# A change to a kernel

A Trainium2 kernel in Tile for eight cores. Each change is traced through the code before it is run; then its result is given, and at the end why.

## The inputs

From the reference program:

~~~python
kernel_name = 'mk_seq_postln_d1_jaxref_r4_80aa3b'
~~~

The reference program's inputs, by name, type and shape, before any split over the cores:

~~~text
L0_attn_x: bfloat16 [8, 512, 256]
L0_attn_ln1_w: bfloat16 [256]
L0_attn_ln1_b: bfloat16 [256]
L0_attn_Wqk: bfloat16 [64, 256]
L0_attn_bqk: bfloat16 [64]
L0_attn_Wv: bfloat16 [512, 256]
L0_attn_bv: bfloat16 [512]
L0_attn_Wg: bfloat16 [512, 256]
L0_attn_bg: bfloat16 [512]
L0_attn_Wo: bfloat16 [256, 512]
L0_attn_bo: bfloat16 [256]
L0_attn_ln2_w: bfloat16 [256]
L0_attn_ln2_b: bfloat16 [256]
L0_attn_gamma: bfloat16 [4, 64]
L0_attn_beta: bfloat16 [4, 64]
L0_attn_pos_emb: bfloat16 [65]
L0_ffn_Wfc_s: bfloat16 [256, 1024]
L0_ffn_bfc_s: bfloat16 [1024]
L0_ffn_Wproj_s: bfloat16 [1024, 256]
L0_ffn_bproj_s: bfloat16 [256]
L0_ffn_Wr: bfloat16 [256, 8]
L0_ffn_Wfc: bfloat16 [8, 256, 1024]
L0_ffn_bfc: bfloat16 [8, 1024]
L0_ffn_Wproj: bfloat16 [8, 1024, 256]
L0_ffn_bproj: bfloat16 [8, 256]
~~~

## The kernel

This version passes the check below.

~~~python
import contextlib
import numpy as np
import ml_dtypes
import concourse.bass as bass
from concourse import mybir
from concourse.libnrt import PhysicalAddress, get_dma_mask_from_physical, logical_to_physical_core_id
AF = mybir.ActivationFunctionType
OP = mybir.AluOpType
BF = mybir.dt.bfloat16
F32 = mybir.dt.float32
F16 = mybir.dt.float16
U32 = mybir.dt.uint32
I32 = mybir.dt.int32
E = mybir.EngineType
def _route(arm, rank):
    dst = logical_to_physical_core_id(arm.logical - arm.logical % 8 + rank, arm.node_id_4, trn_type="TRN2")
    return PhysicalAddress.from_phys(dst), get_dma_mask_from_physical(arm.pa.phys, dst)
def _arrivals(arm):
    phys = [logical_to_physical_core_id(arm.logical - arm.logical % 8 + r, arm.node_id_4, trn_type="TRN2") for r in range(8)]
    return sum(bin(get_dma_mask_from_physical(p, phys[0])).count("1") for p in phys[1:])
def input_shard_spec():
    return {"L0_attn_x": (("core_a", "core_b", "hbm"), None, None)}
def _consts():
    P = 128
    r = np.arange(P)
    ident = np.eye(P, dtype=np.float32)
    swap = np.where(r < 64, r, 64 + (r - 64 + 32) % 64)
    perm = np.zeros((P, P), np.float32)
    perm[swap, r] = 1.0
    ff = (r[:, None] % 64 == r[None, :] % 64).astype(np.float32)
    flip = np.zeros((P, P), np.float32)
    flip[r, (r // 64) * 64 + 63 - r % 64] = 1.0
    ones = np.ones((P, P), np.float32)
    ut = (r[:, None] < r[None, :]).astype(np.float32)
    half = 32
    pos = np.arange(512, dtype=np.float32)
    inv = (np.float32(10000.0) ** (-np.arange(half, dtype=np.float32) / np.float32(half))).astype(np.float32)
    sinu = pos[:, None] * inv[None, :]
    sin, cos = np.sin(sinu).T, np.cos(sinu).T
    cs = np.concatenate([cos, cos, -sin, sin], 0)
    one0 = np.zeros((P, P), np.float32)
    one0[0] = 1.0
    cen = np.eye(256, dtype=np.float32) - np.float32(1 / 256)
    cen = np.concatenate([cen[:P], cen[P:]], 1)
    a = np.concatenate([ident, perm, cen], 1).astype(ml_dtypes.bfloat16)
    b = np.concatenate([ff, flip, cs, ones, ut, one0], 1).astype(ml_dtypes.bfloat16)
    iota2 = np.broadcast_to(np.arange(512)[None], (P, 512))
    iotat = np.broadcast_to(np.arange(256)[None], (P, 256))
    aux = np.zeros((P, 4, 4))
    aux[:, :, 0] = r[:, None] + 128 * (np.arange(4) % 2)[None]
    h = np.concatenate([iota2, iotat, aux.reshape(P, 16)], 1).astype(np.float16)
    iota8 = np.broadcast_to(np.arange(8)[None], (P, 8))
    slotid = r[:, None] + 128 * (np.arange(8) % 4)[None]
    f = np.concatenate([iota8, slotid], 1).astype(np.float32)
    return a, b, h, f
def kernel(tc, ins, outs):
    nc = tc.nc
    out = outs[0]
    I = {k.replace("L0_attn_", "").replace("L0_ffn_", "f_"): v for k, v in ins.items()}
    cd = [nc.inline_tensor(v, name=f"k_consts{i}") for i, v in enumerate(_consts())]
    rdram = nc.dram_tensor("k_rel", [1, 128], BF)
    V, S, G, T = nc.vector, nc.scalar, nc.gpsimd, nc.tensor
    def row2(ap):
        return ap.rearrange("(r c) -> r c", c=128)
    with (
        tc.sbuf_pool(name="w", bufs=1) as wp,
        tc.sbuf_pool(name="sb", bufs=2) as sb,
        tc.psum_pool(name="ps", bufs=1) as ps,
        contextlib.ExitStack() as es,
    ):
        def W(shape, dt, name):
            return wp.tile(shape, dt, name=name)
        def mm(shape=(128, 512), dt=F32):
            return ps.tile(list(shape), dt, name="mm", tag="mm", bufs=4)
        def tp(shape=(128, 1024), dt=BF):
            return ps.tile(list(shape), dt, name="tp", tag="tp", bufs=2)
        def ac(shape=(128, 2, 256), dt=F32):
            return ps.tile(list(shape), dt, name="ac", tag="ac", bufs=2)
        es.enter_context(tc.manual_schedule())
        vecA = W([32, 128], BF, "vecA")
        V.memset(vecA[:], 0.0)
        lnw = W([32, 128], BF, "lnw")
        V.memset(lnw[:], 0.0)
        S.preload_act_table_set("sqrt_and_others")
        eps = W([128, 1], F32, "eps")
        V.memset(eps[:], 1e-5)
        wu = W([128, 512], BF, "wu")
        V.memset(wu[:], 0.0)
        neghalf = W([128, 4], F32, "neghalf")
        G.memset(neghalf[:], -0.5)
        brow = W([128, 512], BF, "brow")
        G.memset(brow[:], 0.0)
        q, q2, q3 = nc.sync, nc.scalar, nc.gpsimd
        x = W([128, 4, 256], BF, "x")
        ca = W([128, 768], BF, "ca")
        pe = W([1, 65], BF, "pe")
        wqk = W([128, 256], BF, "wqk")
        wv = W([128, 4, 256], BF, "wv")
        wg = W([128, 4, 256], BF, "wg")
        wo = W([128, 2, 512], BF, "wo")
        w2 = W([128, 256], BF, "w2")
        cb = W([128, 1152], BF, "cb")
        xs = I["x"][0].rearrange("(c p) d -> p c d", p=128)
        q.dma_start(out=x[:, 0:2, :], in_=xs[:, 0:2, :])
        q2.dma_start(out=x[:, 2:4, :], in_=xs[:, 2:4, :])
        q.dma_start(out=ca[:], in_=cd[0][:, :])
        q2.dma_start(out=lnw[0:2], in_=row2(I["ln1_w"]))
        q2.dma_start(out=lnw[2:4], in_=row2(I["ln1_b"]))
        q3.dma_start(out=w2[:], in_=I["ln2_w"][None, :].to_broadcast([128, 256]))
        q3.dma_start(out=pe[:], in_=I["pos_emb"][None, :])
        q.dma_start(out=wqk[:], in_=bass.AP(tensor=I["Wqk"], offset=0, ap=[[0, 2], [256, 64], [1, 256]]))
        q2.dma_start(out=vecA[0:1, 0:64], in_=I["bqk"][None, :])
        q.dma_start(out=wo[:], in_=I["Wo"].rearrange("(c p) d -> p c d", p=128))
        q.dma_start(out=vecA[1:5, 0:64], in_=I["gamma"][:, :])
        q.dma_start(out=vecA[5:9, 0:64], in_=I["beta"][:, :])
        ident, perm, cen = ca[:, 0:128], ca[:, 128:256], ca[:, 256:768].rearrange("p (k d) -> p k d", k=2)
        q.dma_start(out=wv[:], in_=I["Wv"].rearrange("(c p) d -> p c d", p=128))
        q.dma_start(out=vecA[17:19], in_=row2(I["bo"]))
        q.dma_start(out=vecA[13:17], in_=row2(I["bg"]))
        q.dma_start(out=wg[:], in_=I["Wg"].rearrange("(c p) d -> p c d", p=128))
        bvb = W([128, 512], BF, "bvb")
        q.dma_start(out=bvb[:], in_=I["bv"][None, :].to_broadcast([128, 512]))
        q.dma_start(out=cb[:], in_=cd[1][:, :])
        ff, flip, cs = cb[:, 0:128], cb[:, 128:256], cb[:, 256:768]
        ones, ut, one0 = cb[:, 768:896], cb[:, 896:1024], cb[:, 1024:1152]
        b2 = W([128, 256], BF, "b2")
        rel = W([1, 128], BF, "rel")
        vecB = W([88, 128], BF, "vecB")
        late = [lambda: q.dma_start(out=b2[:], in_=I["ln2_b"][None, :].to_broadcast([128, 256]))]
        q.dma_start(out=vecB[64:72], in_=row2(I["f_bfc_s"]))
        q.dma_start(out=vecB[0:64], in_=I["f_bfc"].rearrange("e (r c) -> (e r) c", c=128))
        q.dma_start(out=vecB[72:88], in_=I["f_bproj"].rearrange("e (r c) -> (e r) c", c=128))
        bps = W([128, 256], BF, "bps")
        q.dma_start(out=bps[:], in_=I["f_bproj_s"][None, :].to_broadcast([128, 256]))
        wr = W([128, 2, 8], BF, "wr")
        late[0]()
        q.dma_start(out=wr[:], in_=I["f_Wr"].rearrange("(c p) e -> p c e", p=128))
        ch = W([128, 784], F16, "ch")
        cf = W([128, 16], F32, "cf")
        iota, iotat, aux = ch[:, 0:512], ch[:, 512:768], ch[:, 768:784].rearrange("p (c a) -> p c a", c=4)
        iota8, slotid = cf[:, 0:8], cf[:, 8:16]
        every = [W([128, 8, 512], BF, f"every{h}") for h in range(2)]
        vg = W([128, 8, 512], BF, "vg")
        xga = W([128, 2, 2, 768], BF, "xga")
        yTa = W([128, 2, 2, 768], BF, "yTa")
        yte = [W([128, 2, 512], BF, f"yte{i}") for i in range(3)]
        def bn(c, src, st, mv):
            V.bn_stats(st[:, c, :], src)
            V.bn_aggr(mv[:, c, :], st[:, c, :])
        def rstd(mv, cs_):
            n = cs_.stop - cs_.start
            rs = sb.tile([128, n], F32, name="rs", bufs=8)
            G.tensor_scalar(rs[:], mv[:, cs_, 1], 1e-5, None, OP.add)
            G.tensor_tensor(rs[:], rs[:], neghalf[:, 0:n], OP.pow)
            return rs
        def sd(mv, cs_):
            n = cs_.stop - cs_.start
            r = sb.tile([128, n], F32, name="sd", bufs=8)
            S.activation(r[:], mv[:, cs_, 1], AF.Sqrt, bias=eps[:])
            return r
        def recip(r):
            V.reciprocal(r[:], r[:])
            return r
        def transp(dst, blocks, idn, eng):
            t = tp()
            for n, b in enumerate(blocks):
                T.transpose(t[:, 128 * n : 128 * n + 128], b, ident if idn is None else idn)
            eng(dst, t[:, : 128 * len(blocks)])
        def flat(t):
            return t[:].rearrange("p a b -> p (a b)")
        def warm(n):
            p = mm()
            for _ in range(n):
                T.matmul(p[:], wu[:, 0:128], wu[:], start=True, stop=True)
        warm(10)
        st = W([128, 4, 6], F32, "st1")
        mv = W([128, 4, 2], F32, "mv1")
        xn = W([128, 4, 256], BF, "xn")
        sds = []
        for h in range(2):
            for c in (2 * h, 2 * h + 1):
                bn(c, x[:, c, :], st, mv)
            sds.append(sd(mv, slice(2 * h, 2 * h + 2)))
        S.preload_act_table_set("silu_and_others")
        G.tensor_copy(rel[:], pe[:, 32:33].to_broadcast([1, 128]))
        G.tensor_copy(rel[:, 63:96], pe[:, 0:33])
        G.tensor_copy(rel[:, 31:63], pe[:, 32:0:-1])
        hank = W([128, 64], BF, "hank")
        wfc, wpj = [], []
        srcs = [(I["f_Wfc_s"], I["f_Wproj_s"])] + [(I["f_Wfc"][e], I["f_Wproj"][e]) for e in range(8)]
        for e in range(9):
            a = W([128, 2, 1024], BF, f"wfc{e}")
            if e == 0:
                q.dma_start(out=rdram[0:1, 0:128], in_=rel[:, 0:128])
            q.dma_start(out=a[:], in_=srcs[e][0].rearrange("(c p) h -> p c h", p=128))
            if e == 0:
                q.dma_start(out=hank[:], in_=bass.AP(tensor=rdram, offset=0, ap=[[0, 2], [1, 64], [1, 64]]))
                q.dma_start(out=cf[:], in_=cd[3][:, :])
                q.dma_start(out=ch[:], in_=cd[2][:, :])
            b = W([128, 8, 256], BF, f"wpj{e}")
            q.dma_start(out=b[:], in_=srcs[e][1].rearrange("(c p) h -> p c h", p=128))
            wfc.append(a)
            wpj.append(b)
        woT, woW = W([128, 4, 256], BF, "woT"), W([128, 4, 256], BF, "woW")
        def wot(jj):
            p = mm((128, 2, 256))
            for j in (2 * jj, 2 * jj + 1):
                for k in range(2):
                    T.matmul(p[:, j % 2, :], wo[:, k, 128 * j : 128 * j + 128], cen[:, k, :], start=k == 0, stop=k == 1)
            return p
        wqkT = W([128, 2, 128], BF, "wqkT")
        xT = W([128, 2, 512], BF, "xT")
        xtp = [ac((128, 512), BF) for k in range(2)]
        def xnorm(c):
            V.tensor_scalar(xn[:, c, :], x[:, c, :], mv[:, c, 0:1], sds[c // 2][:, c % 2 : c % 2 + 1], OP.subtract, OP.mult)
            for k in range(2):
                T.transpose(xtp[k][:, 128 * c : 128 * c + 128], xn[:, c, 128 * k : 128 * k + 128], ident)
        cL = W([128, 32], F32, "cL")
        t = tp()
        T.transpose(t[:, 0:32], lnw[:], ident[0:32, 0:32])
        tq = tp()
        for k in range(2):
            T.transpose(tq[:, 128 * k : 128 * k + 128], wqk[:, 128 * k : 128 * k + 128], perm)
        recip(sds[0])
        xnorm(0)
        xnorm(1)
        recip(sds[1])
        warm(2)
        xnorm(2)
        xnorm(3)
        V.tensor_copy(cL[:], t[:, 0:32])
        V.tensor_copy(flat(wqkT), tq[:, 0:256])
        V.tensor_scalar(xT[:, 0, :], xtp[0][:], cL[:, 0:1], cL[:, 2:3], OP.mult, OP.add)
        V.tensor_copy(vecA[0:9, 64:96], vecA[0:9, 32:64])
        V.tensor_copy(vecA[0:9, 96:128], vecA[0:9, 0:32])
        S.activation(xT[:, 1, :], xtp[1][:], AF.Identity, scale=cL[:, 1:2], bias=cL[:, 3:4])
        wop = [wot(0)]
        u_ps = ac((128, 512))
        for k in range(2):
            T.matmul(u_ps[:], wqkT[:, k, :], xT[:, k, :], start=k == 0, stop=k == 1)
        cA = W([128, 32], F32, "cA")
        t = tp()
        T.transpose(t[:, 0:32], vecA[:], ident[0:32, 0:32])
        V.tensor_copy(cA[:], t[:, 0:32])
        wvT = W([128, 2, 512], BF, "wvT")
        transp(flat(wvT), [wv[:, j, 128 * k : 128 * k + 128] for k in range(2) for j in range(4)], None, V.tensor_copy)
        u = W([128, 512], BF, "u")
        S.activation(u[:], u_ps[:], AF.Silu, bias=cA[:, 0:1])
        wgT = W([128, 2, 512], BF, "wgT")
        transp(flat(wgT), [wg[:, j, 128 * k : 128 * k + 128] for k in range(2) for j in range(4)], None, S.copy)
        bob = W([128, 2], BF, "bob")
        G.tensor_copy(bob[:], cA[:, 17:19])
        TT = {}
        def head(h, eng=V):
            tt = W([128, 512], BF, f"T{h}")
            eng.tensor_scalar(tt[:], u[:], cA[:, 1 + h : 2 + h], cA[:, 5 + h : 6 + h], OP.mult, OP.add)
            eng.tensor_tensor(tt[:], tt[:], cs, OP.mult)
            TT[h] = tt
        v = vg[:, 0:4, :]
        gT = vg[:, 4:8, :]
        def val(c):
            p = mm()
            for k in range(2):
                T.matmul(p[:], xT[:, k, 128 * c : 128 * c + 128], wvT[:, k, :], start=k == 0, stop=k == 1)
            return p
        def val2(c, p):
            vb = sb.tile([128, 512], F32, name="vb")
            V.tensor_tensor(vb[:], p[:], bvb[:], OP.add)
            S.activation(v[:, c, :], vb[:], AF.Silu)
        def gate(j):
            p = mm()
            for k in range(2):
                T.matmul(p[:], wgT[:, k, 128 * j : 128 * j + 128], xT[:, k, :], start=k == 0, stop=k == 1)
            S.activation(gT[:, j, :], p[:], AF.Silu, bias=cA[:, 13 + j : 14 + j])
        head(2)
        head(1, G)
        bias = W([128, 128], F32, "bias")
        G.memset(bias[:], -1e30)
        vp = [val(0), val(1)]
        kf = W([128, 512], BF, "kf")
        kfp = ac((128, 512))
        T.matmul(kfp[:], ff, TT[2][:], start=True, stop=True)
        S.copy(kf[:], kfp[:])
        val2(0, vp[0])
        head(3)
        S.copy(woT[:, 0:2, :], wop[0][:])
        wop.append(wot(1))
        bop = tp((128, 256), F32)
        for k in range(2):
            T.matmul(bop[0:1, :], bob[:, k : k + 1], cen[:, k, :], start=k == 0, stop=k == 1)
        S.copy(brow[0:1, 0:256], bop[0:1, :])
        G.tensor_tensor(brow[0:1, 256:512], brow[0:1, 0:256], w2[0:1, :], OP.mult)
        vp.append(val(2))
        lk = W([128, 4, 128], BF, "lk")
        aos = {}
        def ln_bias(c, pool):
            aos[c] = pool((128, 256), F32)
            T.matmul(aos[c][:], one0, brow[:, 0:256], start=True, stop=False)
        p = mm()
        for c in range(4):
            s_ = slice(128 * c, 128 * c + 128)
            T.matmul(p[:, s_], TT[3][:, s_], ff, start=True, stop=True)
        val2(1, vp[1])
        S.copy(flat(lk), p[:])
        vp.append(val(3))
        ln_bias(0, ac)
        ln_bias(1, ac)
        head(0)
        S.copy(woT[:, 2:4, :], wop[1][:])
        w2b = w2[:, None, :].to_broadcast([128, 2, 256])
        G.tensor_tensor(woW[:, 0:2, :], woT[:, 0:2, :], w2b, OP.mult)
        G.tensor_tensor(woW[:, 2:4, :], woT[:, 2:4, :], w2b, OP.mult)
        val2(2, vp[2])
        val2(3, vp[3])
        gate(0)
        bp = tp((128, 64), F32)
        T.matmul(bp[:], flip, hank[:], start=True, stop=True)
        V.tensor_copy(bias[0:64, 0:64], bp[0:64])
        V.tensor_copy(bias[64:128, 64:128], bp[64:128])
        p = mm()
        for c in range(4):
            s_ = slice(128 * c, 128 * c + 128)
            T.matmul(p[:, s_], kf[:, s_], TT[0][:, s_], start=True, stop=True)
        z = W([128, 4, 128], F32, "z")
        V.scalar_tensor_tensor(z[:], p[:].rearrange("p (a b) -> p a b", a=4), 1.0 / 64, bias[:, None, :].to_broadcast([128, 4, 128]), OP.mult, OP.add)
        at = W([128, 4, 128], BF, "at")
        V.scalar_tensor_tensor(at[:], z[:], 0.0, z[:], OP.max, OP.mult)
        gate(1)
        kvp = mm()
        for c in range(4):
            T.matmul(kvp[:], lk[:, c, :], v[:, c, :], start=c == 0, stop=c == 3)
        kv = W([128, 512], BF, "kv")
        S.mul(kv[:], kvp[:], 1.0 / 512)
        gate(2)
        gate(3)
        t = tp()
        T.transpose(t[:, 0:88], vecB[:], ident[0:88, 0:88])
        cB = W([128, 88], F32, "cB")
        S.copy(cB[:], t[:, 0:88])
        S.preload_act_table_set("sqrt_and_others")
        gd = W([128, 4, 512], BF, "gd")
        def attend(h):
            s_ = slice(256 * h, 256 * h + 256)
            for jj in range(2):
                p = mm((128, 2, 256))
                for i in range(2):
                    j = 2 * jj + i
                    T.matmul(p[:, i, :], kv[:, 128 * j : 128 * j + 128], TT[1][:, s_], start=True, stop=False)
                    for c in range(2):
                        T.matmul(p[:, i, 128 * c : 128 * c + 128], v[:, 2 * h + c, 128 * j : 128 * j + 128], at[:, 2 * h + c, :], start=False, stop=c == 1)
                V.tensor_tensor(gd[:, 2 * jj : 2 * jj + 2, s_], p[:], gT[:, 2 * jj : 2 * jj + 2, s_], OP.mult)
        xb = W([128, 4, 256], F32, "xb")
        G.tensor_tensor(xb[:], x[:], b2[:, None, :].to_broadcast([128, 4, 256]), OP.add)
        G.memset(xga[:, :, :, 512:768], 0.0)
        for t in yte:
            G.memset(t[:], 0.0)
        x2 = wv
        x2T = wvT
        y1 = W([128, 4, 256], F32, "y1")
        sq = W([128, 256], F32, "sq")
        mv2 = W([128, 4, 2], F32, "mv2")
        st3, mv3 = W([128, 4, 6], F32, "st3"), W([128, 4, 2], F32, "mv3")
        rsq, rs3, aoc = [None] * 4, [None] * 2, [None] * 4
        def outproj(c):
            for j in range(4):
                T.matmul(aos[c][:], gd[:, j, 128 * c : 128 * c + 128], woT[:, j, :], start=False, stop=j == 3)
            S.activation(sq[:], aos[c][:], AF.Square, scale=1.0 / 16, accum_out=mv2[:, c, 1:2])
            rsq[c] = sd(mv2, slice(c, c + 1))
        def weighted(c, pool):
            ao = aoc[c] = pool((128, 256), F32)
            T.matmul(ao[:], one0, brow[:, 256:512], start=True, stop=False)
            for j in range(4):
                T.matmul(ao[:], gd[:, j, 128 * c : 128 * c + 128], woW[:, j, :], start=False, stop=j == 3)
        def resid1(c):
            recip(rsq[c])
            V.scalar_tensor_tensor(y1[:, c, :], aoc[c][:], rsq[c][:], xb[:, c, :], OP.mult, OP.add)
        def aggr(h):
            for c in (2 * h, 2 * h + 1):
                V.bn_aggr(mv3[:, c, :], st3[:, c, :])
            rs3[h] = sd(mv3, slice(2 * h, 2 * h + 2))
        def norm(c):
            V.tensor_scalar(x2[:, c, :], y1[:, c, :], mv3[:, c, 0:1], rs3[c // 2][:, c % 2 : c % 2 + 1], OP.subtract, OP.mult)
        def x2t(h):
            t = tp((128, 2, 256))
            for i in range(2):
                for k in range(2):
                    T.transpose(t[:, k, 128 * i : 128 * i + 128], x2[:, 2 * h + i, 128 * k : 128 * k + 128], ident)
            return t
        def x2t_copy(h, t, eng=V.tensor_copy):
            eng(x2T[:, :, 256 * h : 256 * h + 256], t[:])
        def norm_act(h):
            recip(rs3[h])
            nb = sb.tile([128, 2], F32, name="nb")
            V.scalar_tensor_tensor(nb[:], mv3[:, 2 * h : 2 * h + 2, 0], -1.0, rs3[h][:], OP.mult, OP.mult)
            for c in (2 * h, 2 * h + 1):
                S.activation(x2[:, c, :], y1[:, c, :], AF.Identity, scale=rs3[h][:, c % 2 : c % 2 + 1], bias=nb[:, c % 2 : c % 2 + 1])
        hs = every[0]
        def logits(h):
            for c in (2 * h, 2 * h + 1):
                for k in range(2):
                    T.matmul(lg[h][:, c % 2, :], x2T[:, k, 128 * c : 128 * c + 128], wr[:, k, :], start=k == 0, stop=k == 1)
        def shared_fc(j, h):
            s_ = slice(0, 512) if h == 2 else slice(256 * h, 256 * h + 256)
            p = mm((128, s_.stop - s_.start))
            for k in range(2):
                T.matmul(p[:], wfc[0][:, k, 128 * j : 128 * j + 128], x2T[:, k, s_], start=k == 0, stop=k == 1)
            S.activation(hs[:, j, s_], p[:], AF.Gelu_apprx_tanh, bias=cB[:, 64 + j : 65 + j])
        attend(0)
        attend(1)
        for c in (0, 1):
            outproj(c)
            weighted(c, tp)
            resid1(c)
            V.bn_stats(st3[:, c, :], y1[:, c, :])
        for c in (2, 3):
            ln_bias(c, mm)
            outproj(c)
        aggr(0)
        for c in (2, 3):
            weighted(c, mm)
        warm(4)
        norm_act(0)
        resid1(2)
        resid1(3)
        V.bn_stats(st3[:, 2, :], y1[:, 2, :])
        V.bn_stats(st3[:, 3, :], y1[:, 3, :])
        aggr(1)
        S.preload_act_table_set("gelu_apprx_tanh_and_others")
        lg = [ac((128, 2, 8)) for h in range(2)]
        x2t_copy(0, x2t(0))
        warm(2)
        recip(rs3[1])
        norm(2)
        norm(3)
        logits(0)
        shared_fc(0, 0)
        shared_fc(1, 0)
        x2b = x
        G.tensor_tensor(x2b[:], x2[:], bps[:, None, :].to_broadcast([128, 4, 256]), OP.add)
        mx = W([128, 4, 8], F32, "mx")
        mi = W([128, 4, 8], U32, "mi")
        def top(h):
            for c in (2 * h, 2 * h + 1):
                V.max(mx[:, c, :], lg[h][:, c % 2, :])
            for c in (2 * h, 2 * h + 1):
                V.max_index(mi[:, c, :], mx[:, c, :], lg[h][:, c % 2, :])
        xt1 = x2t(1)
        shared_fc(2, 0)
        shared_fc(3, 0)
        top(0)
        x2t_copy(1, xt1)
        logits(1)
        top(1)
        for j in range(4, 6):
            shared_fc(j, 2)
        ef = W([128, 4, 2], F32, "ef")
        V.tensor_copy(ef[:], mi[:, :, 0:2])
        i8 = iota8[:, None, None, :].to_broadcast([128, 4, 2, 8])
        eb = ef[:, :, :, None].to_broadcast([128, 4, 2, 8])
        mk = W([128, 2, 4, 2, 8], BF, "mk")
        V.tensor_tensor(mk[:, 0], i8, eb, OP.is_equal)
        V.tensor_tensor(mk[:, 1], i8, eb, OP.is_gt)
        sel = W([128, 2, 4, 8], BF, "sel")
        mkf = mk[:].rearrange("p t c i e -> p (t c) i e")
        V.tensor_tensor(sel[:].rearrange("p t c e -> p (t c) e"), mkf[:, :, 0, :], mkf[:, :, 1, :], OP.add)
        d = W([128, 4], F32, "d")
        V.tensor_tensor(d[:], mx[:, :, 0], mx[:, :, 1], OP.subtract)
        th = W([128, 4], F32, "th")
        S.activation(th[:], d[:], AF.Tanh, scale=0.5)
        rk = tp((128, 8, 8), F32)
        for c in range(4):
            o = 4 * (c // 2)
            T.matmul(rk[:, o : o + 3, :], ones, sel[:, 1, c, None, :].to_broadcast([128, 3, 8]), start=c == 0, stop=False, skip_group_check=True)
        for c in range(4):
            o, i = 4 * (c // 2), c % 2
            T.matmul(rk[:, o + 1 + i, :], ut, sel[:, 0, c, :], start=False, stop=False, skip_group_check=True)
            n = 2 - i
            T.matmul(rk[:, o + 2 + i : o + 4, :], ones, sel[:, 0, c, None, :].to_broadcast([128, n, 8]), start=False, stop=c == 3, skip_group_check=True)
        rk4 = rk[:].rearrange("p (h a) e -> p h a e", h=2)
        tmp = W([128, 4, 2, 8], F32, "tmp")
        for h in range(2):
            V.tensor_tensor(tmp[:, 2 * h : 2 * h + 2], mk[:, 0, 2 * h : 2 * h + 2], rk4[:, h, 1:3, None, :].to_broadcast([128, 2, 2, 8]), OP.mult)
        sl = W([128, 4, 2], F32, "sl")
        V.tensor_reduce(sl[:], tmp[:], axis=mybir.AxisListType.X, op=OP.add)
        G.tensor_copy(aux[:, :, 1], sl[:, :, 0])
        G.tensor_copy(aux[:, :, 2], th[:])
        G.tensor_scalar(aux[:, :, 3], th[:], -0.5, 0.5, OP.mult, OP.add)
        Pm = every[1][:].rearrange("p (c a) f -> p c (a f)", a=2).bitcast(F16)
        pa = [sb.tile([128, 512], F16, name="pa", bufs=4) for c in range(4)]
        for j in range(6, 8):
            shared_fc(j, 2)
        for j in range(4):
            shared_fc(j, 1)
        cnt = W([1, 34], I32, "cnt")
        tot = W([1, 8], F32, "tot")
        def regs(a, b, engines, lo, hi, why):
            _, vv = nc.values_load_multi_w_load_instructions(cnt[0:1, a:b], engines=engines, min_val=lo, max_val=hi, skip_runtime_bounds_check_because=why)
            return list(vv)
        pairs = "counts of at most 512 tokens, clamped to at least 1 on the device"
        first = "counts of at most 256 tokens"
        start = "sums of the counts of at most 512 pairs"
        rest = "the last expert has at most 256 of a half's 512 pairs, so its slots start at 256 or later"
        eng_of = {E.PE: T, E.Activation: S, E.DVE: V}
        def shapes(engine):
            eng = eng_of[engine]
            vals = regs(0, 4, (engine,), 1, 512, pairs) + regs(4, 8, (engine,), 1, 512, pairs)
            for e in range(8):
                eng.move_shape([eng.shape_register(e)], [[(1, vals[e])]])
        def onehot(c, i):
            V.tensor_scalar((Pm[:, c, 0:512] if i else pa[c][:]), iota, sl[:, c, i : i + 1], None, OP.is_equal)
        onehot(0, 0)
        onehot(0, 1)
        V.tensor_copy(tot[:], rk[0:1, 3, :])
        V.tensor_copy(cnt[:, 8:16], rk[0:1, 3, :])
        V.tensor_tensor(tot[:], tot[:], rk[0:1, 7, :], OP.add)
        V.tensor_copy(cnt[:, 16:24], rk[0:1, 0, :])
        V.tensor_copy(cnt[:, 24:32], rk[0:1, 4, :])
        V.tensor_scalar(cnt[:, 0:8], tot[:], 1.0, None, OP.max)
        V.tensor_scalar(cnt[:, 32:34], rk4[0:1, :, 0, 7], -256.0, None, OP.add)
        shapes(E.Activation)
        for c in range(4):
            if c < 3:
                onehot(c + 1, 0)
            V.tensor_tensor(Pm[:, c, 0:512], Pm[:, c, 0:512], pa[c][:], OP.add)
            if c < 3:
                onehot(c + 1, 1)
        acc = [ac() for h in range(2)]
        for h in range(2):
            T.matmul(acc[h][:], ident, x2b[:, h::2, :], start=True, stop=False, skip_group_check=True)
        def shared_proj(c):
            for j in range(8):
                yield T.matmul(acc[c % 2][:, c // 2, :], hs[:, j, 128 * c : 128 * c + 128], wpj[0][:, j, :], start=False, stop=False, skip_group_check=True)
        filler = (m for c in range(4) for m in shared_proj(c))
        for _ in range(8):
            next(filler)
        gp = [[mm() for k in range(2)] for h in range(2)]
        for h in range(2):
            for c in (2 * h, 2 * h + 1):
                for k in range(2):
                    T.matmul(gp[h][k][:], x2[:, c, 128 * k : 128 * k + 128], Pm[:, c, 0:512], start=c % 2 == 0, stop=c % 2 == 1)
        for _ in range(8):
            next(filler)
        shapes(E.PE)
        dve = (E.DVE,)
        n0s = regs(8, 12, dve, 0, 256, first)
        off = [regs(16, 20, dve, 0, 512, start), regs(24, 28, dve, 0, 512, start)]
        for k in range(2):
            S.copy(xga[:, k, 0, 0:512], gp[0][k][:])
        for k in range(2):
            (S.copy if k else V.tensor_copy)(xga[:, k, 1, 0:512], gp[1][k][:])
        tc.no_sync_barrier()
        ax_ps = tp((128, 8, 4), F32)
        for b in range(8):
            for c in (2 * (b // 4), 2 * (b // 4) + 1):
                T.matmul(ax_ps[:, b, :], Pm[:, c, 128 * (b % 4) : 128 * (b % 4) + 128], aux[:, c, :], start=c % 2 == 0, stop=c % 2 == 1)
        ax = W([128, 8, 4], F32, "ax")
        xge, hTs, pp = [None] * 8, [None] * 8, [None] * 8
        def part(buf, e, h):
            return (buf[:, :, h, 256:768] if e == 7 else buf[:, :, h, :])[:, :, bass.ds(off[h][e], 256)]
        def fetch(e):
            t = xge[e] = sb.tile([128, 2, 512], BF, name="xge", bufs=3)
            V.tensor_copy(t[:, :, 0:256], part(xga, e, 0))
            V.tensor_copy(t[:, :, bass.ds(n0s[e], 256)], part(xga, e, 1))
        def fc(e, j):
            pr, ar = T.shape_register(e), S.shape_register(e)
            if j == 0:
                hTs[e] = sb.tile([128, 8, 512], BF, name="hT")
            p = mm()
            for k in range(2):
                T.matmul(p[:].shape_from_register(pr), wfc[1 + e][:, k, 128 * j : 128 * j + 128], xge[e][:, k, 0:512].shape_from_register(pr), start=k == 0, stop=k == 1)
            S.activation(hTs[e][:, j, :].shape_from_register(ar), p[:].shape_from_register(ar), AF.Gelu_apprx_tanh, bias=cB[:, 8 * e + j : 8 * e + j + 1])
        def proj(e, j, ks=(0, 1)):
            pr = T.shape_register(e)
            if pp[e] is None:
                pp[e] = [(mm if e == 7 else tp)((128, 512), F32) for k in range(2)]
            for k in ks:
                T.matmul(pp[e][k][:].shape_from_register(pr), wpj[1 + e][:, j, 128 * k : 128 * k + 128], hTs[e][:, j, :].shape_from_register(pr), start=j == 0, stop=j == 7)
        def collect(e):
            dr, ar = V.shape_register(e), S.shape_register(e)
            dst = yte[e % 3]
            for k in range(2):
                b = cB[:, 72 + 2 * e + k : 73 + 2 * e + k]
                if e == 7 and k:
                    S.activation(dst[:, k, 0:512].shape_from_register(ar), pp[e][k][:].shape_from_register(ar), AF.Identity, bias=b)
                else:
                    V.tensor_scalar(dst[:, k, 0:512].shape_from_register(dr), pp[e][k][:].shape_from_register(dr), b, None, OP.add)
            V.tensor_copy(part(yTa, e, 0), dst[:, :, 0:256])
            V.tensor_copy(part(yTa, e, 1), dst[:, :, bass.ds(n0s[e], 256)])
        fetch(0)
        V.tensor_copy(ax[:], ax_ps[:])
        gt = W([128, 8], F32, "gt")
        V.tensor_tensor(gt[:], ax[:, :, 1], slotid, OP.is_equal)
        V.tensor_tensor(gt[:], gt[:], ax[:, :, 2], OP.mult)
        V.tensor_tensor(gt[:], gt[:], ax[:, :, 3], OP.add)
        Gm = vg
        fetch(1)
        fetch(2)
        shapes(E.DVE)
        n0s += regs(12, 16, dve, 0, 256, first)
        off[0] += regs(20, 23, dve, 0, 512, start)
        off[1] += regs(28, 31, dve, 0, 512, start)
        last_off = regs(32, 34, dve, 0, 256, rest)
        off[0].append(last_off[0])
        off[1].append(last_off[1])
        for j in range(8):
            fc(0, j)
            for _ in range(2):
                next(filler, None)
        def expert(e):
            for j in range(12):
                if e < 7 and j < 8:
                    fc(e + 1, j)
                if j > 3:
                    proj(e, j - 4)
                if e == 0:
                    next(filler, None)
            G.tensor_scalar(Gm[:, e, 0:256], iotat, ax[:, e, 0:1], gt[:, e : e + 1], OP.is_equal, OP.mult)
            if e == 6:
                S.preload_act_table_set("sqrt_and_others")
            collect(e)
            if e + 3 < 8:
                fetch(e + 3)
        y = gd[:].rearrange("p a (b d) -> p (a b) d", d=256)
        def back(b, eng):
            t = mm((128, 512), BF) if b % 2 else tp((128, 512), BF)
            for i in range(2):
                for k in range(2):
                    s_ = 256 * (b % 2) + 128 * i
                    T.transpose(t[:, 256 * i + 128 * k : 256 * i + 128 * k + 128], yTa[:, k, b // 2, s_ : s_ + 128], ident)
            eng(y[:, 2 * b : 2 * b + 2, :].rearrange("p a b -> p (a b)"), t[:])
        def combine_mm(c):
            h, i = c // 2, c % 2
            for b in range(4 * h, 4 * h + 4):
                T.matmul(acc[i][:, h, :], Gm[:, b, 128 * i : 128 * i + 128], y[:, b, :], start=False, stop=b % 4 == 3, skip_group_check=True)
        def last():
            for k in range(2):
                for j in range(8):
                    proj(7, j, (k,))
            G.tensor_scalar(Gm[:, 7, 0:256], iotat, ax[:, 7, 0:1], gt[:, 7:8], OP.is_equal, OP.mult)
            collect(7)
            back(0, S.copy)
            back(2, S.copy)
            back(1, V.tensor_copy)
        expert(0)
        cc = es.enter_context(tc.collective(replica_groups=[list(range(8))], shared_outs=[t[:] for t in every], sems=4))
        for e in range(1, 7):
            expert(e)
        last()
        mine = [W([128, 256], BF, f"mine{c}") for c in range(4)]
        yf = y1
        st4, mv4 = W([128, 4, 6], F32, "st4"), W([128, 4, 2], F32, "mv4")
        rs4 = [None] * 4
        def combine(c):
            a = acc[c % 2][:, c // 2, :]
            combine_mm(c)
            bn(c, a, st4, mv4)
            rs4[c] = sd(mv4, slice(c, c + 1))
            S.copy(yf[:, c, :], a)
        def send(c):
            recip(rs4[c])
            V.tensor_scalar(mine[c][:], yf[:, c, :], mv4[:, c, 0:1], rs4[c][:], OP.subtract, OP.mult)
            rows = out[:, 128 * c : 128 * c + 128, :].rearrange("r p d -> p r d")
            dst = every[c // 2][:, :, 256 * (c % 2) : 256 * (c % 2) + 256]
            for arm in tc.SwitchCoreId([E.Pool, E.SP]):
                rank = arm.logical % 8
                if rank:
                    pa, mask = _route(arm, 0)
                    cc.remote_dma(dst[:, rank, :], mine[c][:], remote_sem=cc.sems[c], pid=pa.pnc, routing_id=pa.rid, dma_engine_mask=mask)
                else:
                    if c == 0:
                        cc.wait_entry_barrier(synchronizes=[t[:] for t in every])
                    nc.sync.dma_start(out=rows[:, 0], in_=mine[c][:])
                    cc.wait_inc(cc.sems[c], _arrivals(arm), acquire=[dst])
                    nc.sync.dma_start(out=rows[:, 1:8], in_=dst[:, 1:8, :])
        combine(0)
        back(3, S.copy)
        send(0)
        for c in range(1, 4):
            combine(c)
            send(c)
~~~

## The check

Each version is built for the chip and then run in the instruction-level simulator with its race detector on. The run must end, and the outputs must be finite and agree with the reference within bounds. A version can fail by a data race, a semaphore race, a deadlock, NaN or inf, wrong values, a read of memory that it has not written, or a refusal by the build. The simulator fills memory that was never written with NaN and refuses most reads of bytes that still belong to an earlier tile. Tile gives a tile its slot at its first write; tiles of one tag take their slots in the order in which the code first writes them, while other ready work may be reordered; a deadlock over slots is found when the kernel is built.

## Change 1, to the kernel above

~~~diff
--- before.py
+++ after.py
@@ -371,13 +371,14 @@
             T.matmul(ao[:], one0, brow[:, 256:512], start=True, stop=False)
             for j in range(4):
                 T.matmul(ao[:], gd[:, j, 128 * c : 128 * c + 128], woW[:, j, :], start=False, stop=j == 3)
-        def resid1(c):
-            recip(rsq[c])
+        def resid1(c, ready=False):
+            if not ready:
+                recip(rsq[c])
             V.scalar_tensor_tensor(y1[:, c, :], aoc[c][:], rsq[c][:], xb[:, c, :], OP.mult, OP.add)
-        def aggr(h):
+        def aggr(h, on_pool=False):
             for c in (2 * h, 2 * h + 1):
                 V.bn_aggr(mv3[:, c, :], st3[:, c, :])
-            rs3[h] = sd(mv3, slice(2 * h, 2 * h + 2))
+            rs3[h] = (rstd if on_pool else sd)(mv3, slice(2 * h, 2 * h + 2))
         def norm(c):
             V.tensor_scalar(x2[:, c, :], y1[:, c, :], mv3[:, c, 0:1], rs3[c // 2][:, c % 2 : c % 2 + 1], OP.subtract, OP.mult)
         def x2t(h):
@@ -419,17 +420,17 @@
         for c in (2, 3):
             weighted(c, mm)
         warm(4)
+        resid1(2)
+        recip(rsq[3])
         norm_act(0)
-        resid1(2)
-        resid1(3)
+        resid1(3, True)
         V.bn_stats(st3[:, 2, :], y1[:, 2, :])
         V.bn_stats(st3[:, 3, :], y1[:, 3, :])
-        aggr(1)
+        aggr(1, True)
         S.preload_act_table_set("gelu_apprx_tanh_and_others")
         lg = [ac((128, 2, 8)) for h in range(2)]
         x2t_copy(0, x2t(0))
         warm(2)
-        recip(rs3[1])
         norm(2)
         norm(3)
         logits(0)
@@ -548,6 +549,7 @@
             S.copy(xga[:, k, 0, 0:512], gp[0][k][:])
         for k in range(2):
             (S.copy if k else V.tensor_copy)(xga[:, k, 1, 0:512], gp[1][k][:])
+        act_off = regs(32, 33, (E.Activation,), 0, 256, rest)[0]
         tc.no_sync_barrier()
         ax_ps = tp((128, 8, 4), F32)
         for b in range(8):
@@ -576,16 +578,19 @@
             for k in ks:
                 T.matmul(pp[e][k][:].shape_from_register(pr), wpj[1 + e][:, j, 128 * k : 128 * k + 128], hTs[e][:, j, :].shape_from_register(pr), start=j == 0, stop=j == 7)
         def collect(e):
-            dr, ar = V.shape_register(e), S.shape_register(e)
+            dr = V.shape_register(e)
             dst = yte[e % 3]
             for k in range(2):
                 b = cB[:, 72 + 2 * e + k : 73 + 2 * e + k]
-                if e == 7 and k:
-                    S.activation(dst[:, k, 0:512].shape_from_register(ar), pp[e][k][:].shape_from_register(ar), AF.Identity, bias=b)
-                else:
-                    V.tensor_scalar(dst[:, k, 0:512].shape_from_register(dr), pp[e][k][:].shape_from_register(dr), b, None, OP.add)
+                V.tensor_scalar(dst[:, k, 0:512].shape_from_register(dr), pp[e][k][:].shape_from_register(dr), b, None, OP.add)
             V.tensor_copy(part(yTa, e, 0), dst[:, :, 0:256])
             V.tensor_copy(part(yTa, e, 1), dst[:, :, bass.ds(n0s[e], 256)])
+        def collect_last():
+            b = [cB[:, 86 + k : 87 + k] for k in range(2)]
+            V.tensor_scalar(part(yTa, 7, 0)[:, 0], pp[7][0][:, 0:256], b[0], None, OP.add)
+            S.activation(yTa[:, 1, 0, 256:768][:, bass.ds(act_off, 256)], pp[7][1][:, 0:256], AF.Identity, bias=b[1])
+            for k in range(2):
+                V.tensor_scalar(part(yTa, 7, 1)[:, k], pp[7][k][:, bass.ds(n0s[7], 256)], b[k], None, OP.add)
         fetch(0)
         V.tensor_copy(ax[:], ax_ps[:])
         gt = W([128, 8], F32, "gt")
@@ -628,37 +633,37 @@
                     s_ = 256 * (b % 2) + 128 * i
                     T.transpose(t[:, 256 * i + 128 * k : 256 * i + 128 * k + 128], yTa[:, k, b // 2, s_ : s_ + 128], ident)
             eng(y[:, 2 * b : 2 * b + 2, :].rearrange("p a b -> p (a b)"), t[:])
-        def combine_mm(c):
+        def combine_mm(c, bs=range(4)):
             h, i = c // 2, c % 2
-            for b in range(4 * h, 4 * h + 4):
-                T.matmul(acc[i][:, h, :], Gm[:, b, 128 * i : 128 * i + 128], y[:, b, :], start=False, stop=b % 4 == 3, skip_group_check=True)
+            for b in bs:
+                T.matmul(acc[i][:, h, :], Gm[:, 4 * h + b, 128 * i : 128 * i + 128], y[:, 4 * h + b, :], start=False, stop=b == 3, skip_group_check=True)
         def last():
             for k in range(2):
                 for j in range(8):
                     proj(7, j, (k,))
             G.tensor_scalar(Gm[:, 7, 0:256], iotat, ax[:, 7, 0:1], gt[:, 7:8], OP.is_equal, OP.mult)
-            collect(7)
+            collect_last()
             back(0, S.copy)
+            t = [mm((128, 256), BF) for i in range(2)]
+            for i in range(2):
+                for k in range(2):
+                    T.transpose(t[i][:, 128 * k : 128 * k + 128], yTa[:, k, 0, 256 + 128 * i : 384 + 128 * i], ident)
+                (S.copy if i else V.tensor_copy)(y[:, 2 + i, :], t[i][:])
             back(2, S.copy)
-            back(1, V.tensor_copy)
         expert(0)
         cc = es.enter_context(tc.collective(replica_groups=[list(range(8))], shared_outs=[t[:] for t in every], sems=4))
         for e in range(1, 7):
             expert(e)
         last()
         mine = [W([128, 256], BF, f"mine{c}") for c in range(4)]
-        yf = y1
         st4, mv4 = W([128, 4, 6], F32, "st4"), W([128, 4, 2], F32, "mv4")
         rs4 = [None] * 4
-        def combine(c):
-            a = acc[c % 2][:, c // 2, :]
-            combine_mm(c)
-            bn(c, a, st4, mv4)
+        def stat(c):
+            bn(c, acc[c % 2][:, c // 2, :], st4, mv4)
             rs4[c] = sd(mv4, slice(c, c + 1))
-            S.copy(yf[:, c, :], a)
         def send(c):
             recip(rs4[c])
-            V.tensor_scalar(mine[c][:], yf[:, c, :], mv4[:, c, 0:1], rs4[c][:], OP.subtract, OP.mult)
+            V.tensor_scalar(mine[c][:], acc[c % 2][:, c // 2, :], mv4[:, c, 0:1], rs4[c][:], OP.subtract, OP.mult)
             rows = out[:, 128 * c : 128 * c + 128, :].rearrange("r p d -> p r d")
             dst = every[c // 2][:, :, 256 * (c % 2) : 256 * (c % 2) + 256]
             for arm in tc.SwitchCoreId([E.Pool, E.SP]):
@@ -672,9 +677,16 @@
                     nc.sync.dma_start(out=rows[:, 0], in_=mine[c][:])
                     cc.wait_inc(cc.sems[c], _arrivals(arm), acquire=[dst])
                     nc.sync.dma_start(out=rows[:, 1:8], in_=dst[:, 1:8, :])
-        combine(0)
+        for c in range(2):
+            combine_mm(c)
+        stat(0)
         back(3, S.copy)
+        stat(1)
         send(0)
-        for c in range(1, 4):
-            combine(c)
-            send(c)
+        combine_mm(2)
+        stat(2)
+        send(1)
+        combine_mm(3)
+        stat(3)
+        send(2)
+        send(3)
~~~

### Trace

**Step 1. The hunks in order.**
- (a) `resid1` gains `ready`; `aggr` gains `on_pool`, which selects `rstd` (Pool, tag "rs") in place of `sd` (Scalar, tag "sd").
- (b) `resid1(2)` and `recip(rsq[3])` move ahead of `norm_act(0)`; `aggr(1, True)`; `recip(rs3[1])` is dropped.
- (c) `act_off` is a Scalar-engine register from `cnt[0:1, 32:33]`.
- (d) `collect` loses its Scalar branch. `collect_last` goes from the PSUM tiles `pp[7]` (tag "mm") straight into `yTa`, without `yte`.
- (e) `combine_mm` takes local block numbers. `last` replaces `back(1)` by two "mm" tiles of 128 x 256 BF.
- (f) `yf` and its copy go. `stat` and `send` read `acc` in PSUM.
- (g) The tail is reordered.

**Step 2. Hunk (a): is `rs3[1]` the same quantity?** Formerly `sd` gave sqrt(var + eps) and `recip(rs3[1])` inverted it. Now `rstd` does `G.tensor_scalar(rs[:], mv[:, cs_, 1], 1e-5, None, OP.add)` and then `OP.pow` with `neghalf[:, 0:n]`, n = 2. That is already the inverse, so dropping the reciprocal is right. Every operand is in SBUF, so the PSUM ban on Pool is not touched. `neghalf` is memset at the top. `rs` has eight slots of a few bytes and is used once. `norm_act(1)` is never called, so nothing inverts it again.

**Step 3. Hunk (b): is every reciprocal taken once?** `resid1(0)` and `resid1(1)` take their own. `resid1(2)` inverts `rsq[2]`; `recip(rsq[3])` inverts `rsq[3]`; `resid1(3, True)` skips. One each. `norm_act(0)` still does `recip(rs3[0])`. "mm" slots: `aos[2]`, `aos[3]`, `aoc[2]`, `aoc[3]` fill four, and `warm(4)` needs a fifth. `aos[2]` is freed by the Square activation in `outproj(2)`, which waits on nothing after `warm`. No cycle.

**Step 4. Hunk (c): the register.** `cnt[:, 32:34]` is written by `V.tensor_scalar(cnt[:, 32:34], rk4[0:1, :, 0, 7], -256.0, ...)` before the `regs` call. Element 32 is half 0's start of expert 7 minus 256, which matches the origin of `yTa[:, 1, 0, 256:768]`. With a range of 0 to 256 and a width of 256 the access ends by 512 of 512. In bounds.

**Step 5. Hunk (d): destinations.** Half 0 holds 512 pairs (256 tokens, two each). Take an even split: each expert has 64 pairs in a half, so expert 7 starts at 448 and `act_off` is 192. The write covers 448 to 703. Slots 448 to 511 are real; 512 to 703 are padding. `back` and the new transposes read only up to 512, so surplus columns are harmless as values. Half 1 is alike, written by Vector for both k. The Scalar write into `yTa` overlaps `collect(6)`'s Vector writes, and Tile tracks write after write on a tile. Destinations are sound.

**Step 6. Hunk (d): sources. Who wrote columns 0 to 255 of `pp[7][0]`?** The only writer is `T.matmul(pp[e][k][:].shape_from_register(pr), ...)`, with `pr = T.shape_register(7)`. That register is set by `eng.move_shape([eng.shape_register(e)], [[(1, vals[e])]])` to the expert's pair count over both halves, from `cnt[:, 0:8]` = max(tot, 1). There are 512 tokens with two experts each, hence 1024 pairs over eight experts: 128 on average. With 128, the eight matmuls j = 0 to 7 each write columns 0 to 127 of the 512-column bank, and none writes column 128 or later.

The first new read is `pp[7][0][:, 0:256]`: columns 128 to 255 are not written by this tile. The Scalar instruction reads `pp[7][1][:, 0:256]` the same way. The third reads `bass.ds(n0s[7], 256)`: with n0 = 64, columns 64 to 319, of which 128 to 319 are unwritten.

Could any count close this? The last read needs n0 + 256 <= n0 + n1, so n1 = 256: every token of the second half would have to choose expert 7. Inputs drawn at random do not do that.

**Step 7. What lies in those columns?** The "mm" tag rotates over four slots. Earlier occupants such as `gp[h][k]` wrote all 512 columns; the `fc` tiles wrote only their expert's count. So columns past the count hold finite leftovers of some earlier tile: neither NaN nor this tile's data. `start=j == 0` does not help: the Trainium skill's page "PSUM — Partial Sum Buffer" says `first_mm` clears bits over the bank, not data, so nothing is put in those columns.

**Step 8. Did the earlier version read past the count too?** It read PSUM with `pp[e][k][:].shape_from_register(dr)`, exactly the written width. The wide reads were of `dst[:, :, 0:256]` and `dst[:, :, bass.ds(n0s[e], 256)]` in `yte`, whose three tiles are long-lived and zeroed by `for t in yte: G.memset(t[:], 0.0)`. That memset made the surplus legal. The change drops that staging for expert 7, and nothing writes the surplus in PSUM. On silicon the leftovers would only reach padding, but the check refuses a read of bytes that still belong to an earlier tile.

**Step 9. Hunk (d): the bank.** Scalar reads `pp[7][1]`, and Vector later reads the same bank. That page counts two engines' reads of one bank as a collision, but Tile serializes any same-bank pair of engines within a tensor. `pp[7][0]` sits in another bank.

**Step 10. Hunk (e): blocks.** `back(0)` gives y 0 and 1; the new loop reads `yTa[:, k, 0, 256 + 128 * i : 384 + 128 * i]` and gives y 2 and 3; `back(2)` gives 4 and 5; `back(3)` gives 6 and 7. `combine_mm(0)` and `(1)` use 0 to 3, all written. For c = 2 and 3 the blocks are 4 to 7, after `back(3)`. The "mm" slots: `pp[7]` holds two, and the `fc(7, ...)` tiles are freed by their activations. No cycle.

**Step 11. Hunks (f) and (g): `acc` shared by c and c + 2.** `combine_mm(2)` writes the second half of `acc[0]`'s bank; `stat(0)` and `send(0)` precede it in the code. `combine_mm(3)` follows `send(1)`. The accumulations use `start=False`, so no bits are cleared. Vector has one PSUM input in each. Sound.

**Step 12. Weighing.** Only steps 6 to 8 leave a fault: `collect_last` reads 256 columns where the matmuls wrote about 128. It occurs on every schedule with ordinary routing. Values would stay right if the read were allowed, so F is unlikely; E would need never-written bytes, and these banks were filled earlier. The forecast is a refused read of another tile's leftovers at the first instructions of `collect_last`. What remains open is whether a register-shaped write is credited with the whole tile.

Verdict before the run: it reads memory that it has not written, or goes out of bounds (chance of passing: 17 in 100).

### Result

The version read memory that it had not written, or went out of bounds.

~~~text
concourse.bass_interp.WorkerFailure: Worker process crashed during simulation: 1 (exit code 1), 2 (exit code 1), 3 (exit code 1), 4 (exit code 1), 5 (exit code 1), 6 (exit code 1), 7 (exit code 1), 8 (exit code 1)
Worker 1 raised RuntimeError: Attempt to read data for psum tensor mm_1407 (id: 144) accessed memory that's potentially conflicting with
- mm_748 (line 74, id: 61)
- mm_1075 (line 74, id: 88)
~~~

## Trying a fix

Step 6 found this fault: `mm_1407` is likely one of the `pp[7]` tiles, and its columns past the count still belong to `mm_748` and `mm_1075`. The repair must write all 512 columns while `collect_last` keeps reading PSUM directly.

~~~diff
--- before.py
+++ after.py
@@ -577,5 +577,7 @@
                 pp[e] = [(mm if e == 7 else tp)((128, 512), F32) for k in range(2)]
             for k in ks:
-                T.matmul(pp[e][k][:].shape_from_register(pr), wpj[1 + e][:, j, 128 * k : 128 * k + 128], hTs[e][:, j, :].shape_from_register(pr), start=j == 0, stop=j == 7)
+                if e == 7 and j == 0:
+                    T.matmul(pp[e][k][:], wu[:, 0:128], wu[:], start=True, stop=False, skip_group_check=True)
+                T.matmul(pp[e][k][:].shape_from_register(pr), wpj[1 + e][:, j, 128 * k : 128 * k + 128], hTs[e][:, j, :].shape_from_register(pr), start=e < 7 and j == 0, stop=j == 7, skip_group_check=e == 7)
         def collect(e):
             dr = V.shape_register(e)
~~~

`wu` is still zero, so one full-width matmul per `pp[7]` tile writes zeros to 512 columns and sets their written-bits. The eight counted matmuls then add to them. All three wide reads end by column 512, and their surplus lands in padding of `yTa`. No tile or slot is added. The risk is a hidden fault in the reordered tail, which the trace found sound. Chance of passing: 85 in 100.

The patched version passed the check.

The run confirms that full-width zeroing of `pp[7]` ends the refusal; it does not test `skip_group_check` apart, and the patched version was not run on a chip. The patch cures the fault, keeps the direct reads and adds two full-width matmuls. "All three wide reads" is a miscount: `collect_last` has three read expressions, but its loop over `k` makes four instructions.

## Why change 1 failed

The stated check refuses bytes that still belong to an earlier tile, and a write at the register's width claims that width alone. Before the change, `pp[7]` was read at that same width, and the wide reads were of `yte`, which `G.memset(t[:], 0.0)` had filled.

On a chip (not run) the leftovers should do no harm. By the code's indices they land at slot 512 or later in `yTa`, and the transposes read slots 0 to 511 only.

The trace in hindsight. The forecast before the run was right, and steps 6 to 8 decided it. The numbers hold on recount: 1024 pairs, 128 per expert on average, columns 64 to 319 for n0 = 64.

One slip is in step 8, "It read PSUM with `pp[e][k][:].shape_from_register(dr)`": for expert 7 and k = 1 the earlier code used `shape_from_register(ar)` on Scalar. The width is the same count, so the finding stands.

The refusal, and the pass of the patched version once `pp[7]` was written in full, settle the doubt left in step 12: a register-shaped write is not credited with the whole tile.

To carry over. When a change replaces a staging buffer by direct PSUM reads, compare the width of each new read with the register-set width of the matmuls that write it, and check whether the removed buffer had been zeroed to cover the difference.
